# A change to a kernel

A Trainium2 kernel in raw Bass. Each change is traced through the code before it is run; then its result is given, and at the end why.

## The inputs

From the reference program:

~~~python
kernel_name = 'mk_adaln_d2_jaxref_r8_f3b044'
~~~

The reference program's inputs, by name, type and shape:

~~~text
L0_attn_x: float32 [32, 256, 128]
L0_attn_W_qkv: float32 [384, 128]
L0_attn_b_qkv: float32 [384]
L0_attn_W_out: float32 [128, 128]
L0_attn_b_out: float32 [128]
L0_ffn_Wr: float32 [128, 8]
L0_ffn_W1: float32 [8, 128, 512]
L0_ffn_W2: float32 [8, 512, 128]
L0_c: float32 [32, 128]
L0_wmod: float32 [128, 768]
L1_attn_ln_scale: float32 [128]
L1_attn_ln_bias: float32 [128]
L1_attn_wq: float32 [128, 128]
L1_attn_wk: float32 [128, 128]
L1_attn_wv: float32 [128, 128]
L1_ffn_rms_w: float32 [128]
L1_ffn_gate_w: float32 [8, 128]
L1_ffn_W1: float32 [8, 128, 512]
L1_ffn_b1: float32 [8, 512]
L1_ffn_W2: float32 [8, 512, 128]
L1_ffn_b2: float32 [8, 128]
L1_c: float32 [32, 128]
L1_wmod: float32 [128, 768]
~~~

## The kernel

This version passes the check below. Parts that the changes do not touch are left out, as marked.

~~~python
import itertools
from contextlib import ExitStack
import concourse.bass as bass
from concourse import mybir
F32 = mybir.dt.float32
BF16 = mybir.dt.bfloat16
I32 = mybir.dt.int32
ACT = mybir.ActivationFunctionType
ALU = mybir.AluOpType
AX = mybir.AxisListType
P = 128
B, S, D = 32, 256, 128
# ... lines 13 to 15 left out
HELD = 8
OUT = 4
H, HD = 16, 8
HH = H // 2
# ... lines 20 to 30 left out
REGION = B * S + TOK
SLOTS = {0: (2 * B * S + E * (TOK - 1)) // TOK, 1: (B * S + E * (TOK - 1)) // TOK}
# ... lines 33 to 35 left out
LIN = HD * len(PRODUCTS)
MROW = P - 2
BLOCK = 16
NB = S // BLOCK
BROW = 64
SA, CA, GA, SB, CB, GB = range(6)
# ... lines 42 to 53 left out
    def after(self, b, n=None):
        return 2 * self.per + b * self.per + (self.per if n is None else n)
class Transfers:
# ... lines 57 to 60 left out
    def start(self, eng):
        for h in self.handles:
            for x in h if isinstance(h, list) else [h]:
                eng.sem_inc(x, self.step * self.begun)
    def of(self, k):
        return self.step * (k + 1 + self.begun)
class Chain:
# ... lines 68 to 70 left out
    def link(self, ins):
        self.mark(ins)
        self.settle()
    def mark(self, ins):
        ins.then_inc(self.handle, 1)
        self.n += 1
# ... lines 77 to 84 left out
    def apart(self):
        self.eng.sem_inc(self.handle, 1)
        self.n += 1
    def loop(self, i, per):
        self.base, self.n, self.entry, self.per = self.n_before + i * per, 0, self.n_before, per
    def before(self):
        self.n_before = self.base + self.n
# ... lines 92 to 97 stand in the diff
            return ctx.enter_context(nc.sbuf_tensor(name, shape, dt))
        def sem(name):
            return ctx.enter_context(nc.semaphore(name))
        def dram(name, shape, dt=F32):
            return nc.dram_tensor(name, shape, dt, kind="Internal").ap()
        mod_rows = [dram(f"mod_rows{l}", (B, 6 * D)) for l in range(2)]
        gate_rows = dram("gate_rows", (B, 2 * D))
        x_mid = [dram(f"x_mid{n}", (B * S, D)) for n in range(3)]
        gathered = [dram(f"gathered{l}", (E * REGION + TAIL * TOK, WIDTH[l])) for l in range(2)]
        expert_out = [dram("expert_out0", (CHOICES[0] * B * S + PADS * TOK, D)), out.rearrange("b s d -> (b s) d")]
# ... lines 108 to 119 left out
        token_ids = sb("token_ids", [P, B, NT])
        wq, wk, wv = (sb(n, [P, 2, P]) for n in ("wq", "wk", "wv"))
        wo = sb("wo", [P, P])
# ... lines 123 to 126 left out
        vo_bias = sb("vo_bias", [P, 2])
        out_bias = sb("out_bias", [P, 1])
        ln_cols = sb("ln_cols", [P, 3])
        gate_w = sb("gate_w", [P, 2, E])
        cT = sb("cT", [P, 2, B])
        silu = sb("silu", [P, 2, B])
        wmod = sb("wmod", [P, 2, 6 * D])
        modT = [sb(f"modT{l}", [P, 6, B]) for l in range(2)]
        gob = sb("gob", [P, B])
        mod_sb = sb("mod_sb", [B, 6 * D])
# ... lines 137 to 140 left out
        X = [sb(f"X{u}", [P, NT, D]) for u in range(2)]
# ... lines 142 to 148 left out
        qk = sb("qk", [P, 2, D])
# ... lines 150 to 159 left out
        On = [sb(f"On{u}", [P, NT, H, HD]) for u in range(2)]
# ... lines 161 to 176 left out
        h3 = shared[:, :].rearrange("p (v t w) -> p v t w", v=HELD, t=NT)
# ... lines 178 to 205 left out
        A = [ctx.enter_context(nc.psum_tensor(f"A{n}", [P, NT, S], F32)) for n in range(2)]
        Bp = [ctx.enter_context(nc.psum_tensor(f"B{n}", [P, 2, NT, S], F32)) for n in range(2)]
        M0 = ctx.enter_context(nc.psum_tensor("M0", [P, 512], F32))
        M1 = ctx.enter_context(nc.psum_tensor("M1", [P, 512], F32))
        M0b = M0[:, :].bitcast(BF16)
        x_view = [a["x"].rearrange("b (t p) d -> b p t d", p=P)] + [
            m.rearrange("(b t p) d -> b p t d", t=NT, p=P) for m in x_mid]
        loads = [
# ... lines 214 to 219 left out
            (wq[:, :, :], a["wq"]), (wk[:, :, :], a["wk"]), (wv[:, :, :], a["wv"]), (wo[:, :], a["wo"]),
            (qk_bias[:, :], a["qk_bias"]), (q_scale[:, :], a["q_scale"]), (vo_bias[:, :], a["vo_bias"]),
            (ln_cols[:, :], a["ln_cols"]), (wv_id[:, :], a["wv_id"]), (gate_w[:, :, :], a["gate_w"]),
        ]
# ... lines 224 to 238 stand in the diff
            def _(sp):
                for dst, src in first_loads:
# ... lines 241 to 264 stand in the diff
                for l in range(2):
                    for j in range(6):
                        pe.matmul(mod_cols[l][:, j * B:(j + 1) * B], wmod[:, l, j * D:(j + 1) * D], silu[:, l, :],
                                  start=True, stop=True)
# ... lines 269 to 276 stand in the diff
                    pool.memset(stack[u][:, :, :, :], 0.0).then_inc(stack_zero, 1)
            @block.vector
            def _(dve):
                ch = Chain(dve, set_dve)
# ... lines 281 to 284 left out
                for u in range(2):
                    ch.mark(dve.memset(slots_of(vals[u])[:, :, :, :, HD], 1.0))
                ch.mark(dve.memset(ones_row[:, :], 1.0))
                ch.mark(dve.memset(eps_col[:, 0:1], EPS))
                ch.mark(dve.memset(eps_col[:, 1:2], EPS_IN))
                ch.mark(dve.memset(ones_col[:, :, :], 1.0))
                dve.wait_ge(set_act, 1)
# ... lines 292 to 323 stand in the diff
                    handed = attention(nc, layer, block, locals())
                    experts(nc, layer, block, handed, locals())
LEAD, LAG = 3, 7
BUFFER = (0, 1, 1, 1, 0, 1, 0, 1)
HOLD = 4
def run_ticks(tick):
    for i in range(-LEAD, B + LAG):
        tick(lambda off, n=2: (i + off, (i + off) // n, (i + off) % n) if 0 <= i + off < B else None)
# ... lines 332 to 334 left out
SMALL_FROM = B - GROUP
# ... lines 336 to 343 left out
def attention(nc, l, block, g):
    (X, XR, X1, st, mv, rs, xn, hT, rem, parts, stack, vals, mx, mneg, mrow, probs, heads, rsum, On, OnT, yT,
     st2, mv2, rs2, shift, shift2, xn2, front_rows, back_rows, xb, qs_bias, h2, h3, h2T, eps_col, lg, rt, r1, sel, slot_in, token_ids, run) = (g[n] for n in (
        "X XR X1 st mv rs xn hT rem parts stack vals mx mneg mrow probs heads rsum On OnT yT "
        "st2 mv2 rs2 shift shift2 xn2 front_rows back_rows xb qs_bias h2 h3 h2T eps_col lg rt r1 sel slot_in token_ids run").split())
    A, Bp, M0, M1, M0b, ident, ident_b, slope_ident, dist = (g[n] for n in
        "A Bp M0 M1 M0b ident ident_b slope_ident dist".split())
    wq, wk, wv, wo, qk_bias, q_scale, modT, gob, gate_w, ln_cols = (g[n] for n in
        "wq wk wv wo qk_bias q_scale modT gob gate_w ln_cols".split())
    before_tri, ones_b, rev_iota, mod_rows, gathered, x_view, region_row = (g[n] for n in
        "before_tri ones_b rev_iota mod_rows gathered x_view region_row".split())
    gate_rows, ga_rows, wv_ga, wv_id = (g[n] for n in "gate_rows ga_rows wv_ga wv_id".split())
# ... lines 356 to 361 left out
    mod = modT[l]
    def sem(name):
        return nc.alloc_semaphore(f"L{l}_{name}")
    def signal(name, per):
        return Signal(sem(name), per)
# ... lines 367 to 372 stand in the diff
        return Transfers([sem(f"{name}{u}") for u in range(n)], dmas, begun)
    x_in = transfers("x_in", 1)
    front_in = transfers("front_in", 4)
    back_in = transfers("back_in", 1 if l else 2)
# ... lines 377 to 379 left out
    stack_in = Transfers([[sem(f"stack_in{u}{h}") for h in range(2)] for u in range(2)], len(PRODUCTS))
    m_in = Transfers([[sem(f"m_in{u}{h}") for h in range(2)] for u in range(2)], 1)
# ... lines 382 to 387 left out
    y_view = expert_out[0][0:2 * B * S, :].rearrange("(c b t p) d -> c b p t d", c=2, b=B, p=P)
# ... lines 389 to 405 left out
    dve_order, act_order, pool_order = sem("dve_order"), sem("act_order"), sem("pool_order")
    def start(eng, *sigs):
        for s in sigs:
            eng.sem_inc(s.handle, 2 * s.per)
    @block.sync
    def _(sp):
        def rows_of(view, b):
            return view[bass.ds(b, 1)].rearrange("o p t d -> (o p) t d")
        def mod_of(layer, b, first, n):
# ... lines 415 to 421 stand in the diff
                sp.wait_ge(h_stats.handle, h_stats.after(b - 2))
                sp.wait_ge(x2_out[u], x2_out.of(k - 1))
                sp.dma_start(X[u][:, :, :], rows_of(x_view[1], b)).then_inc(x_in[u], 16)
                for c in range(2):
                    sp.dma_start(Y[u][:, c, :, :], rows_of(y_view[c], b)).then_inc(front_in[u], 16)
                sp.dma_start(front_rows[u][:, 0:2, :], mod_of(1, b, SA, 2)).then_inc(front_in[u], 16)
                sp.dma_start(gb_row[u][:, :, :], mod_of(0, b, GB, 1)).then_inc(front_in[u], 16)
# ... lines 429 to 434 stand in the diff
            sp.wait_ge(x2_ready.handle, x2_ready.after(b))
            sp.dma_start(rows_of(x_view[2], b), X[u][:, :, :]).then_inc(x2_out[u], 16)
        def load_x2(b, k, u):
            sp.wait_ge(base_ready.handle, base_ready.after(b - 2))
            sp.wait_ge(x2_out[u], x2_out.of(k))
            sp.dma_start(XR[u][:, :, :], rows_of(x_view[2], b)).then_inc(x2_in[u], 16)
        def load_ga(b, k, u):
            sp.wait_ge(wv_ready.handle, wv_ready.after(b - 2))
            sp.dma_start(ga_rows[u][:, :], gate_rows[bass.ds(b, 1), :].broadcast_to([P, 2 * D])).then_inc(ga_in[u], 16)
        def stack_up(b, k, u, half):
            if half == 0:
                sp.wait_ge(split.handle, split.after(b))
            sp.wait_ge(b_scores.handle, b_scores.after(b - 2, 4 * half + 4))
            for r, (pq, pk) in enumerate(PRODUCTS):
                src = parts[u][:, :, :, :].rearrange("p q r s -> p (q r) s")
                sp.dma_start(stack[u][HD * r:HD * r + HD, HH * half:HH * half + HH, :, :],
                             src[64 * half:64 * half + 64, pq:4 + pk:3 + pk - pq, :])\
                    .then_inc(stack_in[u][half], 16)
        def stack_max(b, k, u, half):
            sp.wait_ge(mT_read.handle, mT_read.after(b, half + 1))
            sp.dma_start(stack[u][MROW:MROW + 2, HH * half:HH * half + HH, 0, :], mrow[half][:, :])\
                .then_inc(m_in[u][half], 16)
        def load_gate(b, k, u, q, v):
# ... lines 458 to 463 stand in the diff
        weights = [piece for e in range(E) for piece in
                   ((w1[:, e, :], a[f"w1_{l}"][:, e, :]), (w2[:, e, :, :], a[f"w2_{l}"][:, e, :, :]))]
        if l == 1:
            weights += [(b1[:, :, :], a["b1"]), (b2[:, :, :], a["b2"].broadcast_to([P, E, D]))]
        more_weights = iter(weights)
        for t in (x_in, front_in, x2_out):
# ... lines 470 to 476 left out
        def tick(at):
# ... lines 478 to 497 left out
                else:
                    store_x1(*at(-2))
            if l and at(1):
# ... lines 501 to 506 stand in the diff
        run_ticks(tick)
        pads = a["pads"][:, 0:WIDTH[l]].rearrange("(j r) w -> j r w", r=TOK)
        sp.dma_start(gathered[l][E * REGION:E * REGION + TAIL * TOK, :].rearrange("(j r) w -> j r w", r=TOK),
                     pads[E:PADS]).then_inc(padded, 16)
        sp.wait_ge(run_ready, 1)
        for e in range(E):
            r = sp.value_load(run_i[0:1, e:e + 1], min_val=e * REGION, max_val=(e + 1) * REGION - TOK)
            sp.dma_start(gathered[l][bass.ds(r, TOK), :], pads[e]).then_inc(padded, 16)
        sp.wait_ge(padded, 16 * (E + 1))
# ... lines 516 to 521 stand in the diff
        start(pool, split, h2_ready, *([wv_ready, x2_ready] if l else []))
        ch = Chain(pool, pool_order)
        def low_part(b, k, u):
            pool.wait_ge(qk_mid.handle, qk_mid.after(b))
            pool.tensor_tensor(parts[u][:, :, 2, :], rem[:, :, :], parts[u][:, :, 1, :], ALU.subtract)\
                .then_inc(split.handle, 1)
        def add_experts(b, k, u):
            pool.wait_ge(x_in[u], x_in.of(k))
            pool.wait_ge(front_in[u], front_in.of(k))
            y = Y[u]
            ch.link(pool.tensor_tensor(y[:, 0, :, :], y[:, 0, :, :], y[:, 1, :, :], ALU.add))
            ch.link(pool.tensor_tensor(y[:, 0, :, :], y[:, 0, :, :], gb_row[u][:, :, :].broadcast_to([P, NT, D]), ALU.mult))
            pool.tensor_tensor(X[u][:, :, :], X[u][:, :, :], y[:, 0, :, :], ALU.add).then_inc(x2_ready.handle, 1)
        def gate_values(b, k, u):
            pool.wait_ge(ga_in[u], ga_in.of(k))
            pool.wait_ge(v_proj.handle, v_proj.after(b - 2))
            pool.tensor_tensor(wv_ga[u][:, :], wv_id[:, :], ga_rows[u][:, :], ALU.mult).then_inc(wv_ready.handle, 1)
        def modulate(b, k, u, q, v):
# ... lines 540 to 542 left out
            ch.link(pool.tensor_tensor(h2[:, v, :, 0:D], xn2[:, :, :],
                                       back_rows[u][:, CB - GA:CB - GA + 1, :].broadcast_to([P, NT, D]), ALU.mult))
            pool.tensor_tensor(h2[:, v, :, 0:D], h2[:, v, :, 0:D],
                               back_rows[u][:, SB - GA:SB - GA + 1, :].broadcast_to([P, NT, D]), ALU.add)\
                .then_inc(h2_ready.handle, 1)
        def scatter(b, k, u, q, v):
# ... lines 549 to 552 left out
            for c in range(n_choice):
                for t in range(NT):
                    place = slot_in[v // GROUP][:, c, (v % GROUP) * NT + t:(v % GROUP) * NT + t + 1]
                    pool.indirect_dma_start(gathered[l], bass.IndirectOffsetOnAxis(ap=place, axis=0),
                                            (h3 if l else h2)[:, v, t, :], None).then_inc(scat_out[v], 16)
# ... lines 558 to 570 left out
        for v in range(HELD):
            pool.wait_ge(scat_out[v], scat_out.of(B // HELD - 1))
        pool.sem_inc(all_scattered, 1)
    @block.scalar
    def _(act):
# ... lines 576 to 578 left out
        ch = Chain(act, act_order)
        act.preload_act_table_set("natural_log_exp_and_others")
        def rsqrt_of(b, var, dst, ready, sig, eps=eps_col[:, 0:1]):
            act.wait_ge(ready.handle, ready.after(b))
# ... lines 583 to 592 left out
        def normed(x, scale, dst, sig, bias=None):
            for t in range(NT):
                if bias is None:
                    ins = act.activation(dst[:, t, :], x[:, t, :], ACT.Copy, scale=scale[:, t:t + 1])
# ... lines 597 to 599 left out
                if t < NT - 1:
                    ch.mark(ins)
            ins.then_inc(sig.handle, 1)
        def first_norm(b, k, u):
            act.wait_ge(shifted.handle, shifted.after(b))
            act.wait_ge(xn_T.handle, xn_T.after(b - 2))
            normed(X[u], rs[u], xn[u], h_rows if l else xn_ready, shift[u])
        def second_norm(b, k, u, q, v):
            act.wait_ge(shifted2.handle, shifted2.after(b))
            act.wait_ge(h2_ready.handle, h2_ready.after(b - 1))
            normed(h3[:, v, :, BASE:BASE + D] if l else X1[u][:, :, :], rs2, xn2, xn2_ready, shift2)
        def rms_norm(b, k, u, q, v):
            act.wait_ge(rms_rsqrt.handle, rms_rsqrt.after(b))
            normed(h2[:, v, :, 0:D], rs2, h3[:, v, :, 0:D], h3_ready)
        def first_h(b, k, u):
            act.wait_ge(xn_T.handle, xn_T.after(b))
            act.wait_ge(v_proj.handle, v_proj.after(b - 2))
            act.activation(hT[u][:, :], M0[:, 0:S], ACT.Identity,
                           bias=ln_cols[:, 1:2] if l else mod[:, SA, bass.ds(b, 1)],
                           scale=ln_cols[:, 0:1] if l else mod[:, CA, bass.ds(b, 1)]).then_inc(h_ready.handle, 1)
        def high_part(b, k, u):
            act.wait_ge(qk_proj.handle, qk_proj.after(b))
            for half in range(2):
                act.wait_ge(stack_in[u][half], stack_in.of(k - 1))
            src, dst = Bp[0][:, 0, :, :], parts[u][:, :, 0, :]
            if l:
                ins = act.activation(dst, src, ACT.Copy)
            else:
                ch.mark(act.activation(dst[:, 0, :], src[:, 0, :], ACT.Identity, bias=qs_bias[:, 0:1]))
                ins = act.activation(dst[:, 1, :], src[:, 1, :], ACT.Identity, bias=qk_bias[:, 1:2])
            ins.then_inc(qk_high.handle, 1)
        def mid_part(b, k, u):
            act.wait_ge(qk_rem.handle, qk_rem.after(b))
            act.activation(parts[u][:, :, 1, :], rem[:, :, :], ACT.Copy).then_inc(qk_mid.handle, 1)
        def values(b, k, u):
# ... lines 635 to 638 left out
            act.activation(slots_of(vals[u])[:, :, :, :, 0:HD], v.rearrange("p t (q h d) -> p t q h d", q=2, h=HH),
                           ACT.Copy).then_inc(v_ready.handle, 1)
        def max_rows(b, k, u, half):
            act.wait_ge(m_T.handle, m_T.after(b, half + 1))
            act.wait_ge(m_in[1 - u][half], m_in.of(k - 1 + u))
            act.activation(mrow[half][:, :], M0b[0:2 * HH, 2 * S:3 * S], ACT.Copy).then_inc(mT_read.handle, 1)
        def exps(b, k, u, c):
# ... lines 646 to 648 left out
            act.activation(probs[c % 4][:, :, :, :], Bp[BUFFER[c]][:, :, :, :], ACT.Exp,
                           scale=EXP_SCALE[l][c // 4]).then_inc(b_exp.handle, 1)
        def head_sums(b, k, u, s):
            act.wait_ge(pv.handle, pv.after(b, 2 * s + 2))
            act.wait_ge(o_T.handle, o_T.after(b - 1, s + 1))
            act.activation(heads[s][:, :], M1[:, 0:S], ACT.Copy).then_inc(o_read.handle, 1)
        def read_on(b, k, u):
            act.wait_ge(on_T.handle, on_T.after(b))
            act.activation(OnT[:, :], M0[:, 0:S], ACT.Copy).then_inc(onT_read.handle, 1)
        def read_y(b, k, u):
            act.wait_ge(y_proj.handle, y_proj.after(b))
            act.activation(yT[:, :], M0[:, S:2 * S], ACT.Identity, bias=gob[:, bass.ds(b, 1)],
                           scale=mod[:, GA, bass.ds(b, 1)]).then_inc(y_read.handle, 1)
        def second_h(b, k, u):
# ... lines 663 to 665 left out
            else:
                act.activation(h2T[:, :], M0[:, 0:S], ACT.Copy).then_inc(h2T_read.handle, 1)
# ... lines 668 to 721 left out
    def _(dve):
# ... lines 723 to 726 left out
        ch = Chain(dve, dve_order)
# ... lines 728 to 750 left out
        def first_stats(b, k, u):
            dve.wait_ge(x_in[u], x_in.of(k))
            moments(X[u], st, mv[u], stats)
        def shift_of(mv, rs, dst, sig):
            dve.scalar_tensor_tensor(out=dst[:, :], in0=mv[:, :, 0], scalar=-1.0, in1=rs[:, :], op0=ALU.mult,
                                     op1=ALU.mult).then_inc(sig.handle, 1)
# ... lines 757 to 765 left out
        def modulate_rows(b, k, u):
# ... lines 767 to 769 left out
            ch.link(dve.tensor_tensor(xn[u][:, :, :], xn[u][:, :, :],
                                      front_rows[u][:, SA:SA + 1, :].broadcast_to([P, NT, D]), ALU.add))
# ... lines 772 to 776 left out
        def remainder(b, k, u):
            dve.wait_ge(qk_high.handle, qk_high.after(b))
            dve.wait_ge(split.handle, split.after(b - 1))
            src, high = Bp[0][:, 0, :, :], parts[u][:, :, 0, :]
            if l:
                ins = dve.tensor_tensor(rem[:, :, :], src, high, ALU.subtract)
            else:
                ch.mark(dve.scalar_tensor_tensor(out=rem[:, 0, :], in0=src[:, 0, :], scalar=qs_bias[:, 0:1],
                                                 in1=high[:, 0, :], op0=ALU.add, op1=ALU.subtract))
                ins = dve.scalar_tensor_tensor(out=rem[:, 1, :], in0=src[:, 1, :], scalar=qk_bias[:, 1:2],
                                               in1=high[:, 1, :], op0=ALU.add, op1=ALU.subtract)
            ins.then_inc(qk_rem.handle, 1)
        def row_max(b, k, u, h):
# ... lines 790 to 792 left out
            dve.tensor_reduce(mx[u][:, h, :], A[h % 2][:, :, :], AX.X, ALU.max).then_inc(a_max.handle, 1)
        def split_max(b, k, u, half):
            dve.wait_ge(a_max.handle, a_max.after(b, HH * (half + 1)))
            dve.wait_ge(m_T.handle, m_T.after(b - 1, half + 1))
            v = mx[u][:, HH * half:HH * half + HH, :].rearrange("p h t -> p t h")
            ch.link(dve.tensor_scalar(mneg[:, half, :, 0, :], v, -1.0, None, ALU.mult))
            dve.scalar_tensor_tensor(out=mneg[:, half, :, 1, :], in0=v, scalar=-1.0, in1=mneg[:, half, :, 0, :],
                                     op0=ALU.mult, op1=ALU.subtract).then_inc(m_split.handle, 1)
        def normalise(b, k, u, s):
# ... lines 802 to 808 left out
            o = M1[:, S:2 * S].rearrange("p (t h w) -> p t h w", t=NT, h=HH)
            ch.link(dve.reciprocal(rsum[:, :, :], o[:, :, :, HD]))
            dve.tensor_tensor(On[u][:, :, HH * s:HH * s + HH, :], o[:, :, :, 0:HD],
                              rsum[:, :, :].unsqueeze(3).broadcast_to([P, NT, HH, HD]), ALU.mult)\
                .then_inc(o_norm.handle, 1)
        def x1_of(u, v):
            return h3[:, v, :, BASE:BASE + D] if l else X1[u][:, :, :]
        def gated_base(b, k, u):
# ... lines 817 to 819 left out
            dve.tensor_tensor(xb[u][:, :, :], XR[u][:, :, :],
                              M0[:, :].rearrange("p (t n) -> p t n", t=NT)[:, :, D:2 * D], ALU.add)\
                .then_inc(base_ready.handle, 1)
        def residual(b, k, u, q, v):
            if l:
# ... lines 825 to 827 left out
                dve.tensor_tensor(x1_of(u, v), On[u][:, :, :, :].rearrange("p t h d -> p t (h d)"), xb[u][:, :, :],
                                  ALU.add).then_inc(x1_ready.handle, 1)
            else:
# ... lines 831 to 833 left out
                dve.tensor_tensor(X1[u][:, :, :], XR[u][:, :, :], M0[:, 0:S].rearrange("p (t d) -> p t d", t=NT),
                                  ALU.add).then_inc(x1_ready.handle, 1)
# ... lines 836 to 838 left out
        def rms_moments(b, k, u, q, v):
            dve.wait_ge(h2_ready.handle, h2_ready.after(b))
            for t in range(NT):
                ch.mark(dve.bn_stats(st2[:, t, :], h2[:, v, t, 0:D]))
            aggregate(st2, mv2)
            ch.link(dve.tensor_tensor(mv2[:, :, 0], mv2[:, :, 0], mv2[:, :, 0], ALU.mult))
            dve.tensor_tensor(mv2[:, :, 1], mv2[:, :, 1], mv2[:, :, 0], ALU.add).then_inc(rms_stats.handle, 1)
        def first_of(n, src, top, eq, cand, idx, dst):
            ch.link(dve.tensor_reduce(top, src, AX.X, ALU.max))
            ch.link(dve.tensor_tensor(eq, src, top.unsqueeze(2).broadcast_to([P, n, E]), ALU.is_equal))
            ch.link(dve.tensor_tensor(cand, eq, rev_iota[:, 0:n, :], ALU.mult))
            ch.link(dve.tensor_reduce(idx, cand, AX.X, ALU.max))
# ... lines 851 to 856 left out
        def group_rows(b, v):
            return (h3 if l else h2)[:, v - (group_size(b) - 1):v + 1, :, :].rearrange("p v t w -> p (v t) w")
# ... lines 859 to 861 left out
        def choose_first(b, k, u, q, v):
# ... lines 863 to 867 left out
            ch.mark(dve.tensor_scalar(row[:, :, TOKEN], token_ids[:, bass.ds(b - (size - 1), size), :]
                                      .rearrange("p o t -> p (o t)"), 1.0, None, ALU.mult))
# ... lines 870 to 876 left out
        def choose_second(b, k, u, q, v):
            n, at_logits = group_tiles(b)
            ch.link(dve.scalar_tensor_tensor(out=rt[:, 3, 0:n, :], in0=rt[:, 2, 0:n, :], scalar=-BIG, in1=lg[:, at_logits, :],
                                             op0=ALU.mult, op1=ALU.add))
            first_of(n, rt[:, 3, 0:n, :], r1[:, 2, 0:n], rt[:, 0, 0:n, :], rt[:, 1, 0:n, :], r1[:, 3, 0:n], rt[:, 4, 0:n, :])
            dve.wait_ge(pos.handle, pos.after(group_of(b) - 1))
            dve.tensor_tensor(sel[:, 0:n, :], rt[:, 2, 0:n, :], rt[:, 4, 0:n, :], ALU.add).then_inc(sel_ready.handle, 1)
            dve.tensor_tensor(r1[:, 4, 0:n], r1[:, 2, 0:n], r1[:, 0, 0:n], ALU.subtract).then_inc(w_den.handle, 1)
        def weigh_choices(b, k, u, q, v):
            row, (n, _) = group_rows(b, v), group_tiles(b)
            dve.wait_ge(w_exp.handle, w_exp.after(group_of(b)))
            if l:
                ch.link(dve.tensor_reduce(r1[:, 6, 0:n], rt[:, 4, 0:n, :], AX.X, ALU.add))
                ch.mark(dve.reciprocal(row[:, :, W0], r1[:, 6, 0:n]))
            else:
                ch.link(dve.tensor_scalar(r1[:, 6, 0:n], r1[:, 5, 0:n], 1.0, None, ALU.add))
                ch.link(dve.reciprocal(row[:, :, W0], r1[:, 6, 0:n]))
                ch.mark(dve.tensor_tensor(row[:, :, W1], r1[:, 5, 0:n], row[:, :, W0], ALU.mult))
        def place(b, k, u, q, v):
# ... lines 896 to 898 left out
            ch.link(dve.tensor_tensor(rt[:, 5, 0:n, :], M0[:, PS:PS + n * E].rearrange("p (t e) -> p t e", t=n),
                                      run[:, :].unsqueeze(1).broadcast_to([P, n, E]), ALU.add))
            dve.tensor_tensor(run[:, :], run[:, :], M0[:, PS + GT * E:PS + GT * E + E], ALU.add)\
                .then_inc(pos_read.handle, 1)
            for c in range(n_choice):
                ch.link(dve.tensor_tensor(rt[:, 6 + c, 0:n, :], rt[:, 2 + 2 * c, 0:n, :], rt[:, 5, 0:n, :], ALU.mult))
            for c in range(n_choice):
                ch.mark(dve.tensor_reduce(r1[:, 8 + c, 0:n], rt[:, 6 + c, 0:n, :], AX.X, ALU.add))
# ... lines 907 to 912 stand in the diff
                if at(0) and h not in taken:
                    taken.append(h)
                    row_max(*at(0), h)
            def maxima(first, n):
# ... lines 917 to 924 left out
                    f(*at(off), *args)
            def rows(n, step, off):
                if l == n and at(off):
                    step(*held(at, off))
# ... lines 929 to 934 stand in the diff
            layer(0, first_stats, 2)
            maxima(2, 2)
            layer(0, first_shift, 2)
# ... lines 938 to 942 left out
            rows(1, residual, -2)
# ... lines 944 to 946 left out
            rows(1, second_stats, -2)
# ... lines 948 to 958 left out
            rows(0, residual, -2)
            layer(1, inner_stats, 2)
            maxima(11, 1)
            rows(0, second_stats, -2)
# ... lines 963 to 967 left out
            rows(1, rms_moments, -2)
# ... lines 969 to 975 left out
        ch.link(dve.tensor_scalar(n_tiles[:, :], n_tiles[:, :], float(TOK - 1), None, ALU.add))
        ch.link(dve.tensor_copy(cnt_i[:, :], n_tiles[:, :]))
        ch.link(dve.tensor_scalar(cnt_i[:, :], cnt_i[:, :], TOK.bit_length() - 1, None, ALU.logical_shift_right))
        ch.mark(dve.tensor_copy(n_tiles[:, :], cnt_i[:, :]))
        ch.link(dve.memset(tile_base[:, 0:1], 0.0))
        for e in range(E):
            ch.link(dve.tensor_tensor(tile_base[:, e + 1:e + 2], tile_base[:, e:e + 1], n_tiles[:, e:e + 1], ALU.add))
# ... lines 983 to 985 left out
        ch.link(dve.tensor_tensor(r, tile_iota[:, 0:slots, :], base, ALU.is_ge))
        ch.link(dve.tensor_reduce(tab[:, 0, :], r, AX.X, ALU.add))
        ch.link(dve.tensor_tensor(r, r, base, ALU.mult))
        ch.link(dve.tensor_reduce(tab[:, 1, :], r, AX.X, ALU.max))
        ch.link(dve.tensor_tensor(tab[:, 1, :], tile_iota[:, 0:slots, 0], tab[:, 1, :], ALU.subtract))
        ch.link(dve.tensor_scalar(tab[:, 0, :], tab[:, 0, :], -1.0, None, ALU.add))
        ch.link(dve.tensor_scalar(tab[:, 1, :], tab[:, 1, :], float(TOK), None, ALU.mult))
        ch.mark(dve.scalar_tensor_tensor(out=tile_row[:, 0:slots], in0=tab[:, 0, :], scalar=float(REGION),
                                         in1=tab[:, 1, :], op0=ALU.mult, op1=ALU.add))
        ch.mark(dve.tensor_scalar(tile_rev[:, 0:slots], tab[:, 0, :], -1.0, float(E), ALU.mult, ALU.add))
        ch.link(dve.tensor_scalar(tile_e[:, 0:slots], tab[:, 0, :], float(E - 1), None, ALU.min))
        ch.settle()
        dve.sem_inc(tables_ready, 1)
    @block.tensor
    def _(pe):
        start(pe, xn_T, qk_proj, v_proj, on_T, y_proj, y_T, h2_T, logits, pos, a_scores, m_T, b_scores, pv, o_T)
        def turn(tiles, ready, b, sig):
            pe.wait_ge(ready.handle, ready.after(b))
# ... lines 1004 to 1008 left out
        def turn_h2(b, k, u, q, v):
            turn(by_tile((h3 if l else h2)[:, v, :, :]), h3_ready if l else h2_ready, b, h2_T)
        def project_qk(b, k, u):
# ... lines 1012 to 1014 left out
            pe.matmul(Bp[0][:, 0, 0, :], wq[:, l, :], hT[u][:, :], start=True, stop=True)
            pe.matmul(Bp[0][:, 0, 1, :], wk[:, l, :], hT[u][:, :], start=True, stop=True).then_inc(qk_proj.handle, 1)
# ... lines 1017 to 1032 left out
        def turn_max(b, k, u, half):
            pe.wait_ge(m_split.handle, m_split.after(b, half + 1))
            for t in range(NT):
                ins = pe.transpose(M0b[0:2 * HH, 2 * S + t * P:2 * S + (t + 1) * P],
                                   mneg[:, half, t, :, :].rearrange("p c h -> p (c h)"), ident_b[:, :])
            ins.then_inc(m_T.handle, 1)
        def scores_b(b, k, u, c, hold):
# ... lines 1040 to 1049 left out
            for j in range(2):
                h = 2 * c + j
                for t in range(NT):
                    ins = pe.matmul(Bp[BUFFER[c]][:, j, t, :], stack[u][:, h, 1, t * P:(t + 1) * P],
                                    stack[u][:, h, 0, :], start=True, stop=(l == 1))
                    if l == 0:
                        ins = pe.matmul(Bp[BUFFER[c]][:, j, t, t * P:(t + 1) * P], slope_ident[:, h % HH, :],
                                        dist[:, :], start=False, stop=True)
            ins.then_inc(b_scores.handle, 1)
        def weigh(b, k, u, g):
# ... lines 1060 to 1065 left out
            for t in range(NT):
                for j in range(4):
                    first = (HH * q + 4 * s + j) * VW
                    ins = pe.matmul(M1[VW * j:VW * j + VW, 0:S], vals[u][:, t, first:first + VW],
# ... lines 1070 to 1077 left out
        def project_out(b, k, u):
            pe.wait_ge(onT_read.handle, onT_read.after(b))
            pe.matmul(M0[:, S:2 * S], wo[:, :], OnT[:, :], start=True, stop=True).then_inc(y_proj.handle, 1)
# ... lines 1081 to 1187 left out
def experts(nc, l, block, handed, g):
# ... lines 1189 to 1191 left out
     M0, M1, ln_cols, gathered, expert_out) = (g[n] for n in (
        "ident a region_row tile_iota run run_i cnt_i n_tiles tile_base reached tile_tab "
        "tile_e tile_row tile_rev first_choice row_weight row_dest w1 w2 b1 b2 w1s w2s row_end xt xtT hid yt A Bp "
        "M0 M1 ln_cols gathered expert_out").split())
    slots = SLOTS[l]
    pairs = slots // 2
    def sem(name):
        return nc.alloc_semaphore(f"L{l}_{name}")
    def signals(*names):
        return [Signal(sem(n), 1) for n in names]
    xt_in = Transfers([sem(f"xt_in{u}") for u in range(2)], 1)
    yt_out = Transfers([sem(f"yt_out{v}") for v in range(OUT)], NT, 0)
    extra_in = Transfers([sem(f"extra_in{u}") for u in range(2)], 1)
    xt_T, xtT_ready, w1_staged, w2_staged, end_read, routed, first, hidden, second, y_done = signals(
        "xt_T", "xtT_ready", "w1_staged", "w2_staged", "end_read", "routed", "first_products", "hidden", "second_products", "y_done")
    dve_order, pool_order = sem("tiles_dve_order"), sem("tiles_pool_order")
# ... lines 1208 to 1245 left out
        ch = Chain(pool, pool_order)
# ... lines 1247 to 1263 left out
    def _(dve):
        ch = Chain(dve, dve_order)
        for s in (w1_staged, w2_staged, end_read, routed, y_done) + (() if l else (xtT_ready,)):
            dve.sem_inc(s.handle, 2)
# ... lines 1268 to 1273 left out
        def stage_w2(s, k, u, e):
            dve.wait_ge(second.handle, second.after(s - 2))
            dve.tensor_scalar(w2s[u][:, :, :], w2[:, bass.ds(e, 1), :, :].rearrange("p o f d -> p (o f) d"),
                              1.0, None, ALU.mult).then_inc(w2_staged.handle, 1)
# ... lines 1278 to 1282 left out
        def read_xT(s, k, u):
            dve.wait_ge(xt_T.handle, xt_T.after(s))
            dve.tensor_copy(xtT[u][:, :], (M0, M1)[u][:, 0:TOK]).then_inc(xtT_ready.handle, 1)
        def route(s, k, u):
# ... lines 1287 to 1289 left out
            if l == 0:
# ... lines 1291 to 1297 left out
                dve.scalar_tensor_tensor(out=row_dest[s % OUT][:, :], in0=is_first[:, 1, :], scalar=float(B * S),
                                         in1=x[:, :, TOKEN - D], op0=ALU.mult, op1=ALU.add).then_inc(routed.handle, 1)
            else:
                ch.mark(dve.tensor_scalar(w[:, 0, :], x[:, :, W0 - D], 1.0, None, ALU.mult))
                scattered_before(dve, s)
                dve.tensor_scalar(row_dest[s % OUT][:, :], x[:, :, TOKEN - D], 1.0, None, ALU.mult).then_inc(routed.handle, 1)
        def read_y(s, k, u):
# ... lines 1305 to 1311 left out
            if l:
# ... lines 1313 to 1319 left out
                ins = dve.tensor_tensor(y[:, :, :], y[:, :, :], extra[u][:, :, 0:D], ALU.add)
# ... lines 1321 to 1349 left out
    def _(act):
        act.sem_inc(hidden.handle, 2)
        if l:
            act.sem_inc(xtT_ready.handle, 2)
# ... lines 1354 to 1381 left out
    def _(pe):
        for s in (xt_T, first, second):
            pe.sem_inc(s.handle, 2)
# ... lines 1385 to 1422 left out
def inputs_of(x):
# ... lines 1424 to 1428 left out
    half, d, h8 = np.meshgrid(np.arange(2), np.arange(HD), np.arange(HH), indexing="ij")
    stacked = (16 * h8 + 8 * half + d).reshape(-1)
    stacked1 = (64 * half + 16 * (h8 % 4) + 8 * (h8 // 4) + d).reshape(-1)
    half, h8, d = np.meshgrid(np.arange(2), np.arange(HH), np.arange(HD), indexing="ij")
# ... lines 1433 to 1441 left out
    rows = np.zeros((2, NB, H, 2, S))
    for part, q_side, k_side in ((0, in_block * pos, side), (1, -in_block, side * pos)):
        rows[part, :, :, 0] = np.tile(slope, 2)[None, :, None] * q_side[:, None, :]
# ... lines 1445 to 1495 left out
~~~

## The check

Each version is built for the chip and then run in the instruction-level simulator with its race detector on. The run must end, and the outputs must be finite and agree with the reference within bounds. A version can fail by a data race, a semaphore race, a deadlock, NaN or inf, wrong values, a read of memory that it has not written, or a refusal by the build. The simulator fills memory that was never written with NaN and refuses most reads of bytes that still belong to an earlier tile.

## Change 1, to the kernel above

~~~diff
--- before.py
+++ after.py
@@ -92,6 +92,13 @@
     def done(self, times):
         assert self.n == self.per, (self.n, self.per)
         self.base, self.n = self.entry + times * self.per, 0
+def bounded(dve, ch, m, t):
+    ch.mark(dve.tensor_scalar(m[:, CA::CB - CA, :], m[:, CA::CB - CA, :], 1.0, None, ALU.add))
+    gates = m[:, GA::GB - GA, :]
+    ch.link(dve.tensor_scalar(t, gates, 0.0, 2.0, ALU.is_ge, ALU.mult))
+    ch.link(dve.tensor_scalar(t, t, -1.0, None, ALU.add))
+    ch.link(dve.scalar_tensor_tensor(out=gates, in0=gates, scalar=-1.0, in1=gates, op0=ALU.mult, op1=ALU.max))
+    ch.link(dve.scalar_tensor_tensor(out=gates, in0=gates, scalar=0.25, in1=t, op0=ALU.max, op1=ALU.mult))
 def build(nc, a, out):
     with ExitStack() as ctx:
         def sb(name, shape, dt=F32):
@@ -224,15 +231,14 @@
         first_loads = [(cT[:, :, :], a["cT"]), (wmod[:, 0, :], a["wmod0"]), (wmod[:, 1, :], a["wmod1"])]
         stack_rows = [(stack[u][first:first + n, :, :, :], a[rows].bitcast(BF16))
                       for u in range(2) for rows, first, n in (("block_rows", BROW, 2 * NB), ("max_rows", MROW, 2))]
-        loaded, ready, modp, moded, mod_out = (sem(n) for n in
-            ("setup_loaded", "setup_ready", "setup_products", "setup_modulation", "mod_rows_written"))
+        loaded, ready, modp, x_first, h3_cleared = (sem(n) for n in
+            ("setup_loaded", "setup_ready", "setup_products", "setup_first_images", "setup_rows_cleared"))
         first_loaded = sem("setup_modulation_loaded")
         mods = [mod_sb[:, :], hid[0][0:B, 0:3, :].rearrange("b c s -> b (c s)")]
         mod_cols = [M0[:, 0:6 * B], M1[:, 0:6 * B]]
         mod_low = [A[0][0:B, :, :].rearrange("p t s -> p (t s)"), Bp[0][0:B, 0, :, :].rearrange("p t s -> p (t s)")]
         mod_high = [A[1][0:B, 0, :], Bp[1][0:B, 0, 0, :]]
         stack_zero, stack_loaded = sem("setup_stack_zeroed"), sem("setup_stack_loaded")
-        gates_out = sem("gate_rows_written")
         set_act, set_dve = sem("setup_act_order"), sem("setup_dve_order")
         with nc.Block() as block:
             @block.sync
@@ -241,24 +247,23 @@
                     sp.dma_start(dst, src).then_inc(first_loaded, 16)
                 for dst, src in loads:
                     sp.dma_start(dst, src).then_inc(loaded, 16)
+                for u in range(2):
+                    sp.dma_start(X[u][:, :, :], x_view[0][u]).then_inc(x_first, 16)
                 sp.wait_ge(stack_zero, 2)
                 for dst, src in stack_rows:
                     sp.dma_start(dst, src).then_inc(stack_loaded, 16)
-                for l in range(2):
-                    sp.wait_ge(moded, 8 * (l + 1))
-                    sp.dma_start(mod_rows[l], mods[l]).then_inc(mod_out, 16)
-                sp.dma_start(gate_rows[:, D:2 * D], mods[1][:, GA * D:(GA + 1) * D]).then_inc(gates_out, 16)
-                for f in range(2):
-                    sp.dma_start(gate_rows[:, f * (D // 2):(f + 1) * (D // 2)].rearrange("b (h d) -> b h d", d=HD),
-                                 mods[1][:, GA * D:(GA + 1) * D].rearrange("b (h f d) -> b f h d", f=2, d=HD)[:, f, :, :])\
-                        .then_inc(gates_out, 16)
-                sp.wait_ge(mod_out, 32)
-                sp.wait_ge(gates_out, 48)
+                sp.wait_ge(x_first, 32)
                 sp.wait_ge(stack_loaded, 16 * len(stack_rows))
             @block.scalar
             def _(act):
                 act.wait_ge(first_loaded, 16 * len(first_loads))
                 act.activation(silu[:, :, :], cT[:, :, :], ACT.Exp, scale=-1.0).then_inc(set_act, 1)
+                act.wait_ge(modp, 1)
+                act.activation(mods[0][:, 0:512], mod_low[0], ACT.Copy).then_inc(set_act, 1)
+                act.activation(mods[0][:, 512:768], mod_high[0], ACT.Copy).then_inc(set_act, 1)
+                act.wait_ge(h3_cleared, 1)
+                act.wait_ge(modp, 3)
+                act.activation(mods[1][:, 0:512], mod_low[1], ACT.Copy).then_inc(set_act, 1)
             @block.tensor
             def _(pe):
                 pe.wait_ge(ready, 1)
@@ -269,8 +274,9 @@
                     pe.matmul(mod_low[l], silu[:, l, :], wmod[:, l, 0:512], start=True, stop=True)
                     pe.matmul(mod_high[l], silu[:, l, :], wmod[:, l, 512:768], start=True, stop=True)\
                         .then_inc(modp, 1)
-                pe.wait_ge(loaded, 16 * len(loads))
-                pe.matmul(M1[:, 6 * B:6 * B + 1], wo[:, :], vo_bias[:, 0:1], start=True, stop=True).then_inc(modp, 1)
+                    if l == 0:
+                        pe.wait_ge(loaded, 16 * len(loads))
+                        pe.matmul(M1[:, 6 * B:6 * B + 1], wo[:, :], vo_bias[:, 0:1], start=True, stop=True).then_inc(modp, 1)
             @block.gpsimd
             def _(pool):
                 for u in range(2):
@@ -292,32 +298,22 @@
                 ch.link(dve.tensor_scalar(silu[:, :, :], silu[:, :, :], 1.0, None, ALU.add))
                 ch.link(dve.reciprocal(silu[:, :, :], silu[:, :, :]))
                 dve.tensor_tensor(silu[:, :, :], silu[:, :, :], cT[:, :, :], ALU.mult).then_inc(ready, 1)
-                ch.mark(dve.memset(h3[:, :, :, :], 0.0))
+                dve.memset(h3[:, :, :, :], 0.0).then_inc(h3_cleared, 1)
                 ch.mark(dve.memset(sel[:, :, :], 0.0))
                 dve.wait_ge(loaded, 16 * len(loads))
                 ch.mark(dve.tensor_copy(run[:, :], region_row[:, :]))
                 ch.mark(dve.tensor_tensor(wq[:, :, :], wq[:, :, :], scale_row[:, :, :], ALU.mult))
                 ch.mark(dve.tensor_tensor(qs_bias[:, :], qk_bias[:, 0:1], q_scale[:, 0:1], ALU.mult))
-                for l in range(2):
-                    dve.wait_ge(modp, 3 if l else 1)
-                    m, rows = modT[l], mods[l]
-                    ch.mark(dve.tensor_copy(m[:, :, :].rearrange("p j b -> p (j b)"), mod_cols[l]))
-                    ch.mark(dve.tensor_copy(rows[:, 0:512], mod_low[l]))
-                    ch.link(dve.tensor_copy(rows[:, 512:768], mod_high[l]))
-                    for j in (CA, CB):
-                        dve.tensor_scalar(m[:, j, :], m[:, j, :], 1.0, None, ALU.add).then_inc(moded, 1)
-                        dve.tensor_scalar(rows[:, j * D:(j + 1) * D], rows[:, j * D:(j + 1) * D], 1.0, None,
-                                          ALU.add).then_inc(moded, 1)
-                    for j in (GA, GB):
-                        for g, t in ((m[:, j, :], qk[:, 0, 0:B]), (rows[:, j * D:(j + 1) * D], qk[0:B, 1, 0:D])):
-                            ch.link(dve.tensor_scalar(t, g, 0.0, 2.0, ALU.is_ge, ALU.mult))
-                            ch.link(dve.tensor_scalar(t, t, -1.0, None, ALU.add))
-                            ch.link(dve.scalar_tensor_tensor(out=g, in0=g, scalar=-1.0, in1=g, op0=ALU.mult, op1=ALU.max))
-                            dve.scalar_tensor_tensor(out=g, in0=g, scalar=0.25, in1=t, op0=ALU.max, op1=ALU.mult)\
-                                .then_inc(moded, 1)
+                dve.wait_ge(modp, 1)
+                ch.link(dve.tensor_copy(modT[0][:, :, :].rearrange("p j b -> p (j b)"), mod_cols[0]))
+                bounded(dve, ch, modT[0][:, :, :], qk[:, :, 0:B])
+                dve.wait_ge(modp, 2)
                 ch.link(dve.tensor_tensor(out_bias[:, :], M1[:, 6 * B:6 * B + 1], vo_bias[:, 1:2], ALU.add))
-                dve.wait_ge(moded, 16)
                 ch.link(dve.tensor_scalar(gob[:, :], modT[0][:, GA, :], out_bias[:, 0:1], None, ALU.mult))
+                dve.wait_ge(modp, 3)
+                dve.wait_ge(h3_cleared, 1)
+                ch.mark(dve.tensor_copy(modT[1][:, :, :].rearrange("p j b -> p (j b)"), mod_cols[1]))
+                ch.link(dve.tensor_copy(mods[1][:, 512:768], mod_high[1]))
         for layer in range(2):
             with nc.cleanup_on_exit():
                 with nc.Block(no_gpsimd_drain=True) as block:
@@ -367,6 +363,8 @@
     def signals(*names, per=1):
         return [signal(n, per) for n in names]
     weights_in, lin_in = sem("weights_in"), sem("lin_in")
+    modulated, rows0_out, rows1_out = sem("modulated"), sem("mod_rows0_out"), sem("mod_rows1_out")
+    modTs, mods, qk_spare = g["modT"], g["mods"], g["qk"]
     run_ready, padded = sem("run_ready"), sem("slack_padded")
     all_scattered, tables_ready, all_loaded = sem("all_scattered"), sem("tables_ready"), sem("all_loaded")
     def transfers(name, dmas, begun=1, n=2):
@@ -415,7 +413,9 @@
             return mod_rows[layer][bass.ds(b, 1), first * D:(first + n) * D]\
                 .rearrange("o (j d) -> o j d", j=n).broadcast_to([P, n, D])
         def load_front(b, k, u):
-            if l == 0:
+            if l == 0 and b < 2:
+                sp.sem_inc(x_in[u], 16)
+            elif l == 0:
                 sp.wait_ge(xn_ready.handle, xn_ready.after(b - 2))
                 sp.dma_start(X[u][:, :, :], rows_of(x_view[0], b)).then_inc(x_in[u], 16)
             else:
@@ -429,6 +429,7 @@
         def load_back(b, k, u):
             sp.wait_ge(h2_ready.handle, h2_ready.after(b - 2))
             if l == 0:
+                sp.wait_ge(rows0_out, 16)
                 sp.dma_start(XR[u][:, :, :], rows_of(x_view[0], b)).then_inc(back_in[u], 16)
             sp.dma_start(back_rows[u][:, 1:3, :], mod_of(l, b, SB, 2)).then_inc(back_in[u], 16)
         def store_x2(b, k, u):
@@ -458,6 +459,15 @@
             scattered_before(sp, q, v)
             sp.dma_start(h3[:, v, :, GATE:WX], mod_rows[1][bass.ds(b, 1), GB * D:(GB + 1) * D]
                          .rearrange("o (j d) -> o j d", j=1).broadcast_to([P, NT, D])).then_inc(gate_in[v], 16)
+        def store_modulation():
+            sp.wait_ge(modulated, 1)
+            sp.dma_start(mod_rows[0], mods[0]).then_inc(rows0_out, 16)
+            sp.dma_start(mod_rows[1], mods[1]).then_inc(rows1_out, 16)
+            sp.dma_start(gate_rows[:, D:2 * D], mods[1][:, GA * D:(GA + 1) * D]).then_inc(rows1_out, 16)
+            for half in range(2):
+                sp.dma_start(gate_rows[:, half * (D // 2):(half + 1) * (D // 2)].rearrange("b (h d) -> b h d", d=HD),
+                             mods[1][:, GA * D:(GA + 1) * D].rearrange("b (h f d) -> b f h d", f=2, d=HD)[:, half, :, :])\
+                    .then_inc(rows1_out, 16)
         def store_x1(b, k, u):
             sp.wait_ge(x1_ready.handle, x1_ready.after(b))
             sp.dma_start(rows_of(x_view[1 + 2 * l], b), X1[u][:, :, :]).then_inc(x1_out[u], 16)
@@ -501,6 +511,8 @@
                 load_x2(*at(1))
             if at(0):
                 stack_max(*at(0), 0)
+            if l == 0 and at(0) and at(0)[0] == 0:
+                store_modulation()
             if at(-2):
                 for dst, src in itertools.islice(more_weights, 1):
                     sp.dma_start(dst, src).then_inc(weights_in, 16)
@@ -516,6 +528,8 @@
         sp.wait_ge(weights_in, 16 * len(weights))
         for u in range(2):
             sp.wait_ge(*((x2_in[u], x2_in.of(B // 2 - 1)) if l else (x1_out[u], x1_out.of(B // 2 - 1))))
+        if l == 0:
+            sp.wait_ge(rows1_out, 64)
         sp.sem_inc(all_loaded, 1)
     @block.gpsimd
     def _(pool):
@@ -907,6 +921,11 @@
             ch.settle()
             dve.wait_ge(pos_read.handle, pos_read.after(group_of(b)))
             dve.tensor_copy(slot_in[v // GROUP][:, 0:n_choice, at_slots], r1[:, 8:8 + n_choice, 0:n]).then_inc(slots_ready.handle, 1)
+        def second_modulation():
+            bounded(dve, ch, mods[0].rearrange("b (j d) -> b j d", j=6), qk_spare[0:B, :, :])
+            bounded(dve, ch, modTs[1][:, :, :], qk_spare[:, :, 0:B])
+            bounded(dve, ch, mods[1].rearrange("b (j d) -> b j d", j=6), qk_spare[0:B, :, :])
+            dve.sem_inc(modulated, 1)
         def tick(at):
             taken = []
             def maximum(h):
@@ -929,6 +948,8 @@
             def group(n, step, off):
                 if l == n and group_done(at, off):
                     step(*held(at, off))
+            if l == 0 and at(0) and at(0)[0] == 0:
+                second_modulation()
             step(split_max, -1, 1)
             maxima(0, 1)
             maxima(1, 1)
~~~

### Trace

1. The hunks in order.
 - `bounded`: new DVE helper over columns `CA::CB - CA` and `GA::GB - GA`.
 - Setup semaphores: `moded`, `mod_out` and `gates_out` go; `x_first` and `h3_cleared` arrive.
 - Setup SP: loads `X[0]`, `X[1]`; the stores of `mod_rows` and `gate_rows` go.
 - Setup ACT: evacuates `mod_low[0]`, `mod_high[0]`, `mod_low[1]`.
 - Setup PE: the bias product moves between the two layers' low/high products.
 - Setup DVE: shorter evacuation, with `h3` memset now on `h3_cleared`.
 - Attention: `modulated`, `rows0_out`, `rows1_out`; `load_front` skips two loads; `load_back` waits on `rows0_out`; `store_modulation` and `second_modulation` run at image 0; a final wait of 64.

2. Do the strided slices select the right columns? With CA=1, CB=4, step 3 over six gives 1, 4. With GA=2, GB=5, it gives 2, 5. For `modT`, gates are [128,2,32] and `qk[:, :, 0:B]` is [128,2,32]. For `mods`, 768 columns split into j=6, d=128, so gates are [32,2,128] and `qk_spare[0:B, :, :]` is [32,2,128]. Shapes agree, all operands start at partition 0, and the arithmetic is the removed one: t = 2·(g≥0)−1, |g|, then max with 0.25 times t.

3. Are same-engine dependences in `bounded` covered? The Trainium skill's VectorE page warns that a read after a write on DVE is unsafe without a semaphore. Each gate step uses `ch.link`, which marks and settles. The unsettled first instruction touches columns 1 and 4 only, disjoint from 2 and 5, and the next `link` settles it. The three calls in `second_modulation` share `qk_spare`, but each ends in a `link`. `modulated` is therefore raised after everything has settled.

4. PSUM in setup. `A[n]` is 2·256·4 = 2048 bytes, one bank; `Bp[n]` is 4096 bytes, two banks; M0 and M1 are one each, eight in all. PE raises `modp` to 1 after the layer 0 products (A[0], A[1]), 2 after the bias in M1 column 192, 3 after Bp[0] and Bp[1]. The skill's TensorE page says matmuls complete in program order, so `modp` ≥ 1 also covers the earlier `mod_cols` products.
 At `modp` ≥ 1, ACT reads A[0], A[1] and DVE reads M0, while PE may write M1, Bp[0], Bp[1]: different banks. At ≥ 2 DVE reads M1 and PE is on Bp. At ≥ 3 ACT reads Bp[0] while DVE reads M1 and Bp[1]. No bank is shared. The bias product with `start=True` clears bits in M1, not data, and nothing accumulates there.

5. Semaphores of setup. `dve.wait_ge(set_act, 1)`: could a later ACT increment satisfy it? The later ones wait for `modp`, which needs `ready`, which DVE raises after that wait. Only the first increment can. DVE waits for `loaded` and PE does too; both come from SP DMAs issued before `sp.wait_ge(stack_zero, 2)`. No cycle.

6. `mods[1]` is in `hid[0]`; does the clear of `h3` hit it? The alias is not printed, but ACT waits `h3_cleared` before columns 0:512 and DVE waits it before 512:768, so the write follows the memset either way. ACT and DVE columns are disjoint. ACT's last copies are waited for by nobody in the block; the block's close separates them from the layer block, whose explicit `no_gpsimd_drain=True` points to a drain by default.

7. `modT[0]`: the copy is linked, then `bounded`, then `gob` reads column GA after the settle. `out_bias` is linked first. `modT[1]` stays raw until `second_modulation`; in layer 0 the printed readers use `mod = modT[l]`, index 0, so layer 1 sees the finished form.

8. `X` preload. `x_view[0][u]` is [128, NT, D], matching `X[u]`; SP waits `x_first` 32 = two DMAs. `of(0)` = 16·(0+1+1) = 32. `start` gives 16, the new `sp.sem_inc(x_in[u], 16)` gives 32 for b=0, u=0 and b=1, u=1. For b=2, `of(1)` = 48 from the DMA, issued after `xn_ready.after(0)`. Last image 31: k=15, `of(15)` = 272 = 16·17. Counts close.

9. `store_modulation`: `rows0_out` gets 16 from one DMA; `rows1_out` gets 1 + 1 + 2 = 4 DMAs, 64, equal to the final wait. `mod_rows[0]` is read by `load_back` behind `rows0_out` ≥ 16. Other printed readers of `mod_rows`, `gate_rows` in layer 0: `load_front` takes only X there; `mod_of(0, b, GB, 1)`, `load_gate` and `load_ga` serve layer 1. The 64 is awaited before `all_loaded`.

10. Can SP deadlock at tick 0? SP first does `stack_max` for image 0, half 0, waiting `mT_read`; that needs DVE's `split_max`, while `second_modulation` stands ahead of the tick's `split_max` and waits on no other engine. So `modulated` arrives. The remaining question is whether `load_back(0)` is called before `store_modulation` on SP: then it would wait for a DMA its own queue has not issued. The call lies in the omitted tick lines. What is printed: it waits `h2_ready.after(b - 2)`, and its data serve `residual` and modulation at offset −2 or later, so a call at −1 is natural and follows tick 0. Nothing printed shows an earlier call.

11. Lifetime of `mods[1]` in layer 0. The `hid` writers in `experts` are unseen. Layer 0's printed attention takes `h2` or `X1[u]` where layer 1 takes `h3`: `x1_of`, `turn_h2`, `group_rows`. SP holds `all_loaded` until the DMAs have read `mods[1]`; whether the first `hid` write is behind that lies in omitted lines, though weights need the same signal. `qk` is in no printed name list of either layer function, so `qk_spare` is free.

12. Names: `modT`, `mods` and `qk` are locals of `build`, so `g[...]` finds them. Three semaphores per layer are added; the total cannot be formed.

13. The riskiest access is `load_back`'s read of `mod_rows[0]`, closed by `sp.wait_ge(rows0_out, 16)`; the residual doubt is where its call sits against tick 0. No fault follows from the printed lines, so a pass is forecast, with a hang as the next possibility.

Verdict before the run: it passes the check (chance of passing: 78 in 100).

### Result

The version failed with a data race.

~~~text
PsumBankConflict: PSUM bank conflict (core 0): DVE READ(M1) and the earlier PE WRITE(M1) both use PSUM bank 7, partitions 0-31, and nothing orders them: the earlier instruction is PE instruction #15 and engine DVE is only synchronized with PE instructions through #9.
Prior Instruction I-113 :  PE Matmult out=[dt.float32@M1_set+160:[[512, 128], [1, 32]]] in=[dt.float32@silu_set+32:[[64, 128], [1, 32]], dt.float32@wmod_set+1408:[[1536, 128], [1, 128]]] start_tensor_calc=True stop_tensor_calc=True tile_size=(128, 128) tile_position=(0, 0) 
Current Instruction I-156 : DVE TensorTensor wait:S[setup_products]>=2 out=[dt.float32@out_bias_set:[[1, 128], [1, 1]]] in=[dt.float32@M1_set+192:[[512, 128], [1, 1]], dt.float32@vo_bias_set+1:[[2, 128], [1, 1]]] op=AluOpType.add  update:S[setup_dve_order]++1
~~~

## Trying a fix

The message sets DVE's `out_bias` add, a read of M1 column 192 behind `setup_products` >= 2, against PE #15, a matmul into M1 at offset 160. Counted from the loop, layer 0 issues six `mod_cols` products and low and high (#1 to #8); the bias product is #9 and raises `modp` to 2. Layer 1's six `mod_cols[1]` products, #10 to #15, then write M1 columns 0 to 191; #15 is j = 5. Only #17 raises `modp` to 3. Step 4 put PE on Bp at that point and missed these. The change's early bias product and `wait_ge(modp, 2)` opened the window. DVE must read M1 only after its last PE write, so moving the wait for 3 ahead of `out_bias` suffices. The other setup reads, of A, M0 and Bp, have no such overlap.

~~~diff
--- before.py
+++ after.py
@@ -308,8 +308,7 @@
                 ch.link(dve.tensor_copy(modT[0][:, :, :].rearrange("p j b -> p (j b)"), mod_cols[0]))
                 bounded(dve, ch, modT[0][:, :, :], qk[:, :, 0:B])
-                dve.wait_ge(modp, 2)
+                dve.wait_ge(modp, 3)
                 ch.link(dve.tensor_tensor(out_bias[:, :], M1[:, 6 * B:6 * B + 1], vo_bias[:, 1:2], ALU.add))
                 ch.link(dve.tensor_scalar(gob[:, :], modT[0][:, GA, :], out_bias[:, 0:1], None, ALU.mult))
-                dve.wait_ge(modp, 3)
                 dve.wait_ge(h3_cleared, 1)
                 ch.mark(dve.tensor_copy(modT[1][:, :, :].rearrange("p j b -> p (j b)"), mod_cols[1]))
~~~

At `modp` >= 3 every setup matmul is complete, so both DVE reads of M1 follow all PE writes there, while ACT reads Bp[0], another bank. Counts are unchanged and PE waits for nothing that DVE does after this wait, so no cycle arises. The remaining risk is a hidden fault in the layer blocks: where `load_back` stands against `store_modulation`, or who else uses `hid[0]`, both in left-out lines. Chance of passing: 80 in 100.

The patched version passed the check.

The run confirms that the later wait removes the reported conflict and that nothing else fails the check; the patched version was not run on a chip. It cures the fault but gives up the overlap of `out_bias` and `gob` with layer 1's products, so no wait for `modp` 2 is left. "DVE must read M1 only after its last PE write" is too strong: PE could instead hold those products until DVE has read the bias.

## Why change 1 failed

The deciding rule comes from the Trainium skill's PSUM page: a TensorE write and a VectorE read may not use one bank and quadrant at the same time, even at disjoint columns. Before the change the bias product followed both layers' products, and `dve.wait_ge(modp, 3 if l else 1)` stood ahead of its read.

A run on a chip could be harmed: the page measures `PSUM_COLLISION`, status 1004 and wrong read data when such accesses overlap.

The trace in hindsight. Step 4 went wrong where it says "At ≥ 2 DVE reads M1 and PE is on Bp" and concludes "No bank is shared". It assumed that only the low and high products follow the bias. Writing the PE order out as six, low, high, bias, six, low, high would have put six M1 writes directly behind the `modp` 2 increment.

Step 13's "No fault follows from the printed lines" falls with step 4, since the loop and `mod_cols` are printed.

Step 11 says "weights need the same signal"; the printed lines show SP waiting for `weights_in` before it raises `all_loaded`, but no reader of that signal. The hang left open in step 10 concerns lines that the patched version keeps, and that version passed the simulator.

To carry over. When a change moves a matmul and its increment earlier in a PE loop and lowers the reader's wait to match, list every PE instruction issued after that increment. Compare their PSUM banks and quadrants, not just their columns, with those being read. A shared bank is allowed where the quadrants differ, or where the later PE write waits for the read.
